# A change to a kernel

A Trainium2 kernel in raw Bass. Each change is traced through the code before it is run; then its result is given, and at the end why.

## The inputs

From the reference program:

~~~python
kernel_name = 'mk_decoder_preln_d4_seqx_r4_7c845e'
~~~

The reference program's inputs, by name, type and shape:

~~~text
x: float32 [16, 128, 256]
ctx_1024: float32 [16, 128, 256]
mask_BxS2_bf1: bool [16, 128]
mask_BxSxS2_bk0: bool [16, 128, 128]
L0_attn_Wq: float32 [256, 256]
L0_attn_Wk: float32 [256, 256]
L0_attn_Wv: float32 [256, 256]
L0_attn_Wp: float32 [256, 256]
L0_attn_bp: float32 [256]
L0_xattn_Wq: float32 [256, 256]
L0_xattn_bq: float32 [256]
L0_xattn_Wk: float32 [256, 256]
L0_xattn_bk: float32 [256]
L0_xattn_Wv: float32 [256, 256]
L0_xattn_bv: float32 [256]
L0_xattn_Wo: float32 [256, 256]
L0_xattn_bo: float32 [256]
L0_ffn_router_w: float32 [8, 256]
L0_ffn_w_gate: float32 [8, 512, 256]
L0_ffn_w_up: float32 [8, 512, 256]
L0_ffn_w_down: float32 [8, 256, 512]
L1_attn_qkv_w: float32 [768, 256]
L1_attn_o_w: float32 [256, 256]
L1_attn_norm1_w: float32 [256]
L1_attn_norm2_w: float32 [256]
L1_attn_in_w: float32 [64, 256]
L1_attn_out_w: float32 [256, 64]
L1_attn_A_log: float32 [64, 16]
L1_attn_Bp_w: float32 [16, 64]
L1_attn_Cp_w: float32 [16, 64]
L1_attn_dt_w: float32 [64, 64]
L1_attn_dt_b: float32 [64]
L1_attn_gate_w: float32 [64, 256]
L1_xattn_Wq: float32 [256, 256]
L1_xattn_Wkv: float32 [512, 256]
L1_xattn_Wo: float32 [256, 256]
L1_xattn_nbias: float32 [1]
L1_ffn_shared_gate: float32 [512, 256]
L1_ffn_shared_up: float32 [512, 256]
L1_ffn_shared_down: float32 [256, 512]
L1_ffn_gate_w: float32 [8, 256, 512]
L1_ffn_up_w: float32 [8, 256, 512]
L1_ffn_down_w: float32 [8, 512, 256]
L1_ffn_router_w: float32 [8, 256]
L1_ffn_routing_bias: float32 [8]
L2_attn_Wq: float32 [256, 1024]
L2_attn_Wk: float32 [256, 1024]
L2_attn_Wv: float32 [256, 1024]
L2_attn_Wo: float32 [1024, 256]
L2_attn_bo: float32 [256]
L2_ffn_W1: float32 [256, 1024]
L2_ffn_b1: float32 [1024]
L2_ffn_quantum_phases: float32 [1024]
L2_ffn_quantum_weights_real: float32 [1024]
L2_ffn_quantum_weights_imag: float32 [1024]
L2_ffn_W2: float32 [1024, 256]
L2_ffn_b2: float32 [256]
L3_attn_Wq: float32 [256, 256]
L3_attn_bq: float32 [256]
L3_attn_Wk: float32 [2, 256, 256]
L3_attn_bk: float32 [2, 256]
L3_attn_Wv: float32 [2, 256, 256]
L3_attn_bv: float32 [2, 256]
L3_attn_Wo: float32 [256, 256]
L3_attn_bo: float32 [256]
L3_attn_ln_g: float32 [256]
L3_attn_ln_b: float32 [256]
L3_xattn_Wq: float32 [256, 1024]
L3_xattn_Wk: float32 [256, 1024]
L3_xattn_Wv: float32 [256, 1024]
L3_xattn_Wk_ip: float32 [256, 1024]
L3_xattn_Wv_ip: float32 [256, 1024]
L3_xattn_Wk_ap: float32 [256, 1024]
L3_xattn_Wv_ap: float32 [256, 1024]
L3_xattn_Wo: float32 [1024, 256]
L3_xattn_bo: float32 [256]
L3_xattn_rel_k: float32 [33, 64]
L3_xattn_rel_v: float32 [33, 64]
L3_xattn_alpha: float32 []
L3_xattn_beta: float32 []
L3_ffn_W1: float32 [1024, 256]
L3_ffn_b1: float32 [1024]
L3_ffn_W2: float32 [256, 1024]
L3_ffn_b2: float32 [256]
~~~

## The kernel

This version passes the check below. Parts that the changes do not touch are left out, as marked.

~~~python
from contextlib import ExitStack
import numpy as np
import concourse.bass as bass
from concourse import mybir
ALU = mybir.AluOpType
ACT = mybir.ActivationFunctionType
AX = mybir.AxisListType
F32 = mybir.dt.float32
BF16 = mybir.dt.bfloat16
F16 = mybir.dt.float16
F32R = mybir.dt.float32r
U8 = mybir.dt.uint8
U32 = mybir.dt.uint32
P = 128
NB = 16
D = 256
DC = D // P
H = 16
HD = D // H
HC = H // DC
GB = 4
NG = NB // GB
GT = GB * P
# ... lines 24 to 26 left out
        self.eng, self.sem, self.n, self.base = eng, sem, 0, None
# ... lines 28 to 37 left out
        self.before, self.per, self.n = self.n, per, 0
# ... lines 39 to 48 left out
    def sb(self, name, shape, dt=F32):
        return self.ctx.enter_context(self.nc.sbuf_tensor(f"{self.tag}_{name}", shape, dt))
    def ps(self, name, shape, dt=F32):
        return self.ctx.enter_context(self.nc.psum_tensor(f"{self.tag}_{name}", shape, dt))
    def sem(self, name):
        self.sems.append(self.nc.alloc_semaphore(name=f"{self.tag}_{name}"))
        return self.sems[-1]
# ... lines 56 to 119 left out
def setup(nc, G, A):
    R = Region(nc, "setup")
    s_load, s_step, s_pool = [R.sem(f"x{g}_loaded") for g in range(NG)], R.sem("dve_step"), R.sem("pool_step")
# ... lines 123 to 125 left out
    def _(sp):
        for g in range(NG):
            sp.dma_start(G.x[:, g * GB * D:(g + 1) * GB * D].rearrange("p (b d) -> p b d", b=GB),
                         A["x"][g * GB:(g + 1) * GB].rearrange("b p d -> p b d")).then_inc(s_load[g], 16)
        for dst, src, sem in G.ahead:
# ... lines 131 to 156 left out
    def _(dve):
        step = Step(dve, s_step)
        for g in range(NG):
# ... lines 160 to 163 left out
    R = Region(nc, "finish")
# ... lines 165 to 176 left out
def transposed_attention(nc, G, A, tag, kind, w, cross=False, out_bias=False):
# ... lines 178 to 186 left out
    R = Region(nc, tag)
# ... lines 188 to 193 left out
    xn, xnT = ([R.sb(f"{n}{i}", [P, D]) for i in range(2)] for n in ("xn", "xnT"))
    qk, bd = ([R.sb(f"{n}{i}", [P, 2 * D]) for i in range(2)] for n in ("qk", "bd"))
    V = [R.sb(f"V{i}", [P, 2 * D]) for i in range(4)]
# ... lines 197 to 222 left out
        for dst, src, sem in loads:
# ... lines 224 to 266 left out
    def _(pe):
        pe.wait_ge(loaded, NL)
        def transpose_x(b):
# ... lines 270 to 272 left out
            for c in range(DC):
                ins = nc.tensor.transpose(psXV[:, c * P:(c + 1) * P], xn[b % 2][:, c * P:(c + 1) * P], G.ident[:, :])
# ... lines 275 to 306 left out
        def weigh_values(b):
# ... lines 308 to 314 left out
            for part in range(2):
                for c in range(DC):
                    for e in range(2):
                        for r in range(4):
                            h = 8 * c + 2 * r + e
                            pos = heads(c, r) + e
                            PT = PTa[b % 2] if r < 2 else PTb[b % 2]
# ... lines 322 to 346 left out
    def _(act):
# ... lines 348 to 352 left out
        def normalise(b):
            if b >= 2:
                act.wait_ge(xt_done, b - 1)
            nc.scalar.activation(xn[b % 2][:, :], G.x[:, b * D:(b + 1) * D], ACT.Identity, scale=rstd[:, b:b + 1],
# ... lines 357 to 388 left out
        def square(b, half):
            act.wait_ge((pa_raw, pb_raw)[half], b + 1)
            PT = (PTa, PTb)[half][b % 2][:, :]
# ... lines 392 to 416 left out
    def _(dve):
        step = Step(dve, s_step)
        def normalise(b):
            if b >= 2:
                dve.wait_ge(xt_done, b - 1)
            nc.vector.tensor_scalar(xn[b % 2][:, :], G.x[:, b * D:(b + 1) * D], G.mv[:, b * 2:b * 2 + 1], rstd[:, b:b + 1],
# ... lines 423 to 496 left out
def softmax_attention(nc, G, A, tag, kind, w, normed="layer", cross=False, biased=False, out_bias=False, saved=None, ahead=()):
# ... lines 498 to 507 left out
    R = Region(nc, tag)
    st6 = R.sb("st6", [P, 6 * NB])
    mask2 = R.sb("mask2", [P, 2])
    xn, xnT, oT = ([R.sb(f"{n}{i}", [P, D]) for i in range(2)] for n in ("xn", "xnT", "oT"))
    qk, bd = ([R.sb(f"{n}{i}", [P, 2 * D]) for i in range(2)] for n in ("qk", "bd"))
    NV = 5
    V = [R.sb(f"V{i}", [P, 2 * D]) for i in range(NV)]
# ... lines 515 to 545 left out
        for dst, src, sem in loads:
# ... lines 547 to 583 left out
    def _(pe):
        pe.wait_ge(loaded, NL)
        def transpose_x(b):
# ... lines 587 to 589 left out
            for c in range(DC):
                ins = nc.tensor.transpose(psXV[:, c * P:(c + 1) * P], xn[b % 2][:, c * P:(c + 1) * P], G.ident[:, :])
# ... lines 592 to 758 left out
    def _(dve):
# ... lines 760 to 767 left out
        def normalise(b):
# ... lines 769 to 771 left out
            if normed == "layer":
                nc.vector.tensor_scalar(xn[b % 2][:, :], xb, G.mv[:, b * 2:b * 2 + 1], rstd[:, b:b + 1],
                                        ALU.subtract, ALU.mult).then_inc(xn_ready, 1)
            else:
                dve.wait_ge(layer_ready, b + 1)
                nc.vector.tensor_scalar(xn[b % 2][:, :], xb, G.rrms[:, b:b + 1], None, ALU.mult).then_inc(xn_ready, 1)
# ... lines 778 to 907 left out
def normalised_transpose(nc, G, tag, xT, router=None, logits=None, router_bias=None, loads=(), loaded=None):
    T, NPAIR, NBUF = NB * P, NB // 2, 4
    R = Region(nc, tag)
    rstd = G.rstd
    s_step = R.sem("dve_step")
    xn = [R.sb(f"xn{i}", [P, 2 * D]) for i in range(NBUF)]
# ... lines 914 to 933 left out
    def _(dve):
        step = Step(dve, s_step)
        for n in range(NPAIR):
# ... lines 937 to 940 left out
            for i in range(2):
                b = 2 * n + i
                ins = nc.vector.tensor_scalar(xn[n % NBUF][:, i * D:(i + 1) * D], G.x[:, b * D:(b + 1) * D], G.mv[:, 2 * b:2 * b + 1],
# ... lines 944 to 950 left out
    def _(pe):
# ... lines 952 to 962 left out
        for n in range(NPAIR):
# ... lines 964 to 966 left out
            for i in range(2):
                for c in range(DC):
                    last = nc.tensor.transpose(psX[n % NBUF][:, (c * 2 + i) * P:(c * 2 + i + 1) * P],
                                               xn[n % NBUF][:, i * D + c * P:i * D + (c + 1) * P], G.ident[:, :])
# ... lines 971 to 987 left out
IN3 = H * 64
SEG_ROWS = [sum(SEG[:s]) * NB for s in range(3)]
KEY_UNITS = [(s, j) for s in range(3) for j in range(IN3 // P)]
VALUE_TILES = [(s, r0, min(P, NB * SEG[s] - r0)) for s in range(3) for r0 in range(0, NB * SEG[s], P)]
E, F = 8, 512
FC = F // P
WE = 2 * DC * F + FC * D
NT = (2 * NB * P - E) // P + E
def experts(nc, G, A, tag, softmax_router, shared, keys=False, values=()):
    NS = NB if shared else 0
    n_experts = E + (1 if shared else 0)
    TK = NB * P
    R = Region(nc, tag)
    W = R.sb("W", [P, n_experts * WE])
    xn = R.sb("xn", [P, NB * D])
    NXT = NB if shared else 2
    xT = R.sb("xT", [P, NXT * D])
    rw = R.sb("rw", [P, DC * E])
    rb = R.sb("rb", [P, E]) if tag + "_rbias" in A else None
    rstd = G.rstd
    prob, t1, t2, oh1, oh2, hot, slot, first, counts = (R.sb(n, [P, NB * E]) for n in (
        "prob", "t1", "t2", "oh1", "oh2", "hot", "slot", "first", "counts"))
    m1, m2, key, w1, w2 = (R.sb(n, [P, NB]) for n in ("m1", "m2", "key", "w1", "w2"))
    NC = 2 * NB
    slots, tile_at = R.sb("slots", [P, NC]), R.sb("tile_at", [P, NC])
    tile_of, place_of, choice_no = (R.sb(n, [P, NC], BF16) for n in ("tile_of", "place_of", "choice_no"))
    place_no, tile_no = R.sb("place_no", [P, P], BF16), R.sb("tile_no", [P, NT], BF16)
    row_no, held, entry, source = R.sb("row_no", [P, 1]), R.sb("held", [P, NT]), R.sb("entry", [P, NT]), R.sb("source", [P, NT], U32)
    order, tiles, ends, base = (R.sb(n, [P, E]) for n in ("order", "tiles", "ends", "base"))
    cum, full, past_end = R.sb("cum", [P, 64]), R.sb("full", [P, E * NB]), R.sb("past_end", [P, NT * (E - 1)])
    which, offset = R.sb("which", [P, NT]), R.sb("offset", [P, NT], mybir.dt.int32)
    onesf = R.sb("ones", [P, P])
    st6 = R.sb("st6", [P, 6 * NB])
    NX, NY = 4, 4
    rows_in_out = R.sb("rows_in_out", [P, (NX + NY) * D])
    X = [rows_in_out[:, i * D:(i + 1) * D] for i in range(NX)]
    Y = [rows_in_out[:, (NX + i) * D:(NX + i + 1) * D] for i in range(NY)]
    scratch = xn[:, :].bitcast(BF16)
    places, marks, in_tile = scratch[:, 0:NC * P], scratch[:, NC * P:NC * (P + 2 * NT)], scratch[:, NC * (P + 2 * NT):NC * (P + 3 * NT)]
    dest, spare, below = R.sb("dest", [P, NT], U32), R.sb("spare", [P, NT]), R.sb("below", [P, 1])
    results = W[:, 2 * NB * D * (2 if keys else 1):2 * NB * D * (3 if keys else 2)]
    XT = [R.sb(f"XT{i}", [P, D]) for i in range(2)]
    work = R.sb("work", [P, 4 * F])
    sg, h = ([work[:, (2 * k + i) * F:(2 * k + i + 1) * F] for i in range(2)] for k in range(2))
    hT = [R.sb(f"hT{i}", [P, F]) for i in range(2)]
    psG, psU, psH, psY = (R.ps(n, [P, 512]) for n in ("psG", "psU", "psH", "psY"))
    psX, psR, psC = [R.ps(f"psX{i}", [P, 512]) for i in range(2)], R.ps("psR", [P, 512]), R.ps("psC", [P, 512])
    r_loaded, w_loaded, shared_loaded = R.sem("router_loaded"), R.sem("weights_loaded"), R.sem("shared_weights_loaded")
    std_ready, xn_ready, xt_done, xT_ready, r_done = (R.sem(n) for n in ("std_ready", "xn_ready", "xT_done", "xT_ready", "router_done"))
    const_ready, shifted, e_ready, chosen, c_done, offset_ready = (R.sem(n) for n in (
        "constants_ready", "logits_shifted", "prob_ready", "chosen", "counts_done", "offsets_ready"))
    rows_stored, marked, table_done, indices_ready = (R.sem(n) for n in ("rows_stored", "slots_marked", "slot_table_done", "indices_ready"))
    x_loaded = [R.sem(f"X{i}_loaded") for i in range(NX)]
    xt2_done, XT_ready = R.sem("XT_done"), R.sem("XT_ready")
    g_done, sg_ready, u_done, h_ready, ht_done, hT_ready, y_done, y_ready, x_ready = (R.sem(n) for n in (
        "gate_done", "silu_ready", "up_done", "h_ready", "hT_done", "hT_ready", "y_done", "y_ready", "x_ready"))
    y_stored = [R.sem(f"Y{i}_stored") for i in range(NY)]
    fetched = [R.sem(f"results{g}_fetched") for g in range(NG)]
    s_step = R.sem("dve_step")
# ... lines 1047 to 1057 stand in the diff
        Vs = [W[:, (3 * keys * GB + i) * IN3:(3 * keys * GB + i + 1) * IN3] for i in range(2)]
        value_tiles = [t for t in VALUE_TILES if t[0] in values]
        vw_loaded, vv_done, vv_taken = (R.sem(n) for n in ("value_weights_loaded", "values_done", "values_taken"))
        vv_stored = [R.sem(f"values{i}_stored") for i in range(2)]
    block = R.block()
    NR = 16 * (2 if rb is not None else 1)
    NALL = NS + NT
    def key_half(n):
        return G.KD[n // 2].rearrange("p (b h m) -> p b h m", b=GB, h=2)[:, :, n % 2, :]
    @block.sync
    def _(sp):
        sp.dma_start(rw[:, :], A[tag + "_router"]).then_inc(r_loaded, 16)
        if rb is not None:
            sp.dma_start(rb[:, :], A[tag + "_rbias"]).then_inc(r_loaded, 16)
        if keys:
            for s, n in enumerate(("", "_ip", "_ap")):
                sp.dma_start(wk[s][:, :], A["l3x_Wk" + n]).then_inc(kw_loaded, 16)
        if shared:
            sp.dma_start(W[:, E * WE:(E + 1) * WE], A[tag + "_w"][E]).then_inc(shared_loaded, 16)
        for e in range(E):
            sp.dma_start(W[:, e * WE:(e + 1) * WE], A[tag + "_w"][e]).then_inc(w_loaded, 16)
# ... lines 1079 to 1085 stand in the diff
                sp.dma_start(wv[g], A["l3x_Wv" + ("", "_ip", "_ap")[g]]).then_inc(vw_loaded, 16)
        if values and not keys:
            sp.wait_ge(xt_done, NB)
            sp.wait_ge(rows_stored, 16 * NG)
            sp.wait_ge(u_done, NS)
            load_values()
        if keys:
            if values:
                sp.wait_ge(y_ready, NT)
# ... lines 1095 to 1102 stand in the diff
                sp.dma_start(G.VD[SEG_ROWS[s] + r0:SEG_ROWS[s] + r0 + m, :], Vs[n % 2][0:m, :]).then_inc(vv_stored[n % 2], 16)
            for i in range(2):
                sp.wait_ge(vv_stored[i], 16 * ((len(value_tiles) + 1 - i) // 2))
        sp.wait_ge(r_loaded, NR)
        sp.wait_ge(w_loaded, 16 * E)
        if shared:
            sp.wait_ge(shared_loaded, 16)
        sp.wait_ge(rows_stored, 16 * NG)
        for i in range(NX):
            sp.wait_ge(x_loaded[i], 16 * len(range(i, NT, NX)))
        for g in range(NG):
            sp.wait_ge(fetched[g], 32)
    @block.gpsimd
    def _(pool):
        for e in range(E):
            nc.gpsimd.memset(order[:, e:e + 1], float(E - e)).then_inc(const_ready, 1)
        nc.gpsimd.memset(onesf[:, :], 1.0).then_inc(const_ready, 1)
        nc.gpsimd.memset(first[:, :], 1.0).then_inc(const_ready, 1)
        pool.wait_ge(const_ready, E + 2)
        nc.gpsimd.memset(first[:, :].rearrange("p (e b) -> p e b", e=E)[:, :, 0:1], 0.0).then_inc(const_ready, 1)
        for k in range(NC):
            nc.gpsimd.memset(choice_no[:, k:k + 1], float(k)).then_inc(const_ready, 1)
        pool.wait_ge(rows_stored, 16 * NG)
        pool.wait_ge(indices_ready, 1)
# ... lines 1127 to 1143 stand in the diff
            for i in range(2):
                r0 = 1 + i * TK + g * GT
                o = (2 * g + i) * GB * D
                nc.gpsimd.dma_start(results[:, o:o + GB * D].rearrange("p (b d) -> p b d", d=D),
                                    G.YT[r0:r0 + GT, :].rearrange("(b p) d -> p b d", p=P)).then_inc(fetched[g], 16)
    @block.tensor
    def _(pe):
        def xT_of(b, c):
            o = (b % NXT) * D + c * P
            return xT[:, o:o + P]
        def transpose_x(b):
            pe.wait_ge(xn_ready, b + 1)
            if b >= 2:
                pe.wait_ge(xT_ready, b - 1)
            for c in range(DC):
                ins = nc.tensor.transpose(psX[b % 2][:, c * P:(c + 1) * P], xn[:, b * D + c * P:b * D + (c + 1) * P], G.ident[:, :])
            ins.then_inc(xt_done, 1)
        def route(b):
            if b == 0:
                pe.wait_ge(r_loaded, NR)
            pe.wait_ge(xT_ready, b + 1)
            for c in range(DC):
                ins = nc.tensor.matmul(psR[:, b * E:(b + 1) * E], xT_of(b, c), rw[:, c * E:(c + 1) * E], start=(c == 0), stop=(c == DC - 1))
            ins.then_inc(r_done, 1)
        transpose_x(0)
        for b in range(NB):
# ... lines 1170 to 1177 left out
        def slot_table():
            for k in range(NC):
                if k % (NC // 2) == 0:
                    pe.wait_ge(marked, 1 + k // (NC // 2))
                ins = nc.tensor.matmul(psC[:, 0:2 * NT], places[:, k * P:(k + 1) * P], marks[:, k * 2 * NT:(k + 1) * 2 * NT],
                                       start=(k == 0), stop=(k == NC - 1))
            ins.then_inc(table_done, 1)
        def transpose_rows(k):
            pe.wait_ge(x_loaded[k % NX], 16 * (k // NX + 1))
            if k >= 2:
                pe.wait_ge(XT_ready, k - 1)
            for c in range(DC):
                ins = nc.tensor.transpose(psX[k % 2][:, c * P:(c + 1) * P], X[k % NX][:, c * P:(c + 1) * P], G.ident[:, :])
            ins.then_inc(xt2_done, 1)
        def rows_of(n, c):
            if n < NS:
                return xT_of(n, c)
            return XT[(n - NS) % 2][:, c * P:(c + 1) * P]
        def weights(n, o, size):
            return W[:, E * WE + o:E * WE + o + size] if n < NS else W[:, bass.ds(offsets[n - NS] + o, size)]
        def gate(n):
# ... lines 1199 to 1202 left out
            for c in range(DC):
                ins = nc.tensor.matmul(psG[:, :], rows_of(n, c), weights(n, c * F, F), start=(c == 0), stop=(c == DC - 1))
            ins.then_inc(g_done, 1)
        def up(n):
            if n >= 1:
                pe.wait_ge(h_ready, n)
            for c in range(DC):
                ins = nc.tensor.matmul(psU[:, :], rows_of(n, c), weights(n, DC * F + c * F, F), start=(c == 0), stop=(c == DC - 1))
# ... lines 1211 to 1218 left out
        def down(n):
# ... lines 1220 to 1222 left out
            for j in range(FC):
                ins = nc.tensor.matmul(psY[:, 0:D], hT[n % 2][:, j * P:(j + 1) * P], weights(n, 2 * DC * F + j * D, D),
                                       start=(j == 0), stop=(j == FC - 1))
            ins.then_inc(y_done, 1)
        if shared:
# ... lines 1228 to 1234 left out
        def key_unit(n):
# ... lines 1236 to 1238 left out
            for c in range(DC):
                o = (c * NB + g * GB) * P
                ins = nc.tensor.matmul((psG, psU, psH, psY)[n % 4][:, 0:GB * SEG[s]], wk[s][:, c * IN3 + j * P:c * IN3 + (j + 1) * P],
                                       G.ctxT[:, o:o + GT].rearrange("p (b k) -> p b k", b=GB)[:, :, SEG0[s]:SEG0[s] + SEG[s]],
                                       start=(c == 0), stop=(c == DC - 1))
            ins.then_inc(kk_done, 1)
        if keys:
            pe.wait_ge(kw_loaded, 16 * 3)
            for n in range(10):
                key_unit(n)
            count()
            for n in range(10, 40):
                key_unit(n)
            slot_table()
            for n in range(40, EARLY * HU):
                key_unit(n)
            pe.wait_ge(kk_taken, EARLY * HU)
        for n in range(NALL + 1):
            if n == max(NS - 2, 0):
                for k in range(min(2, NT)):
                    if n + k >= NS:
                        transpose_rows(k)
            if n < NALL:
                if n >= NS:
                    route_tiles(n)
                gate(n)
            if n >= 1:
                transpose_h(n - 1)
            if n < NALL:
# ... lines 1268 to 1274 stand in the diff
            if n >= 1:
                down(n - 1)
        def banks_free():
            pe.wait_ge(sg_ready, NALL)
            pe.wait_ge(h_ready, NALL)
            pe.wait_ge(hT_ready, NALL)
            pe.wait_ge(XT_ready, NT)
            pe.wait_ge(y_ready, NT)
        if keys:
            banks_free()
            for n in range(EARLY * HU, len(units)):
                key_unit(n)
            pe.wait_ge(kk_taken, len(units))
        if values:
            banks_free()
            pe.wait_ge(vw_loaded, 16 * (1 + len(values)))
            for n, (s, r0, m) in enumerate(value_tiles):
                past(pe, vv_taken, 2 * (n - 1))
                for q in range(2):
                    for c in range(DC):
                        o = c * NB * P + SEG_ROWS[s] + r0
                        ins = nc.tensor.matmul((psG, psU, psH, psY)[2 * (n % 2) + q][0:m, :], ck[:, o:o + m],
                                               wv[s][:, c * IN3 + q * 512:c * IN3 + (q + 1) * 512], start=(c == 0), stop=(c == DC - 1))
                    ins.then_inc(vv_done, 1)
    @block.scalar
    def _(act):
        late_roots(nc, G, std_ready)
        for b in range(NB):
            act.wait_ge(xt_done, b + 1)
            if b >= NXT:
                act.wait_ge(r_done, b - NXT + 1)
            nc.scalar.activation(xT[:, (b % NXT) * D:(b % NXT + 1) * D], psX[b % 2][:, 0:D], ACT.Copy).then_inc(xT_ready, 1)
            if b % GB == GB - 1:
                act.wait_ge(xn_ready, b + 1)
                g = b // GB
                nc.scalar.dma_start(G.XN[g * GT:(g + 1) * GT, :].rearrange("(b p) d -> p b d", p=P),
                                    xn[:, g * GB * D:(g + 1) * GB * D].rearrange("p (b d) -> p b d", d=D)).then_inc(rows_stored, 16)
        act.wait_ge(shifted, 1)
        nc.scalar.activation(prob[:, :], prob[:, :], ACT.Exp if softmax_router else ACT.Sigmoid).then_inc(e_ready, 1)
        def silu(n):
            act.wait_ge(g_done, n + 1)
            if n >= 2:
                act.wait_ge(h_ready, n - 1)
            nc.scalar.activation(sg[n % 2], psG[:, :], ACT.Silu).then_inc(sg_ready, 1)
        def take_hT(n):
            act.wait_ge(ht_done, n + 1)
            if n >= 2:
                act.wait_ge(y_done, n - 1)
            nc.scalar.activation(hT[n % 2][:, :], psH[:, :], ACT.Copy).then_inc(hT_ready, 1)
        def take_rows(k):
            act.wait_ge(xt2_done, k + 1)
            if k >= 2:
                act.wait_ge(u_done, NS + k - 1)
# ... lines 1328 to 1335 stand in the diff
        if keys:
            for n in range(EARLY * HU):
                take_keys(n)
# ... lines 1339 to 1350 stand in the diff
            if n >= 1:
                take_hT(n - 1)
            if n + 2 < NALL and n + 2 >= max(NS, 2):
                take_rows(n + 2 - NS)
        if keys:
            act.wait_ge(y_done, NALL)
            for n in range(EARLY * HU, len(units)):
                take_keys(n)
        if values:
            act.wait_ge(y_done, NALL)
            for n, (s, r0, m) in enumerate(value_tiles):
                past(act, vv_stored[n % 2], 16 * (n // 2))
                for q in range(2):
                    act.wait_ge(vv_done, 2 * n + q + 1)
                    nc.scalar.activation(Vs[n % 2][0:m, q * 512:(q + 1) * 512], (psG, psU, psH, psY)[2 * (n % 2) + q][0:m, :], ACT.Copy)\
                        .then_inc(vv_taken, 1)
    @block.vector
    def _(dve):
        step = Step(dve, s_step)
        wide3 = [P, NB, E]
        def by_token(t):
            return t[:, :].rearrange("p (b e) -> p b e", e=E)
        def by_expert(t):
            return t[:, :].rearrange("p (e b) -> p e b", e=E)
        def wide(t):
            return t[:, :].unsqueeze(2).to_broadcast(wide3)
        for b in range(NB):
            if b == HEAD // 2:
                late_inverse(nc, G, dve, step, std_ready)
                step.do(nc.vector.memset(cum[:, :], 1.0))
                step.do(nc.vector.tensor_tensor_scan(which[:, :], cum[:, 0:NT], cum[:, 0:NT], -1.0, ALU.mult, ALU.add))
            nc.vector.tensor_scalar(xn[:, b * D:(b + 1) * D], G.x[:, b * D:(b + 1) * D], G.mv[:, 2 * b:2 * b + 1], rstd[:, b:b + 1],
# ... lines 1383 to 1404 left out
            step.do(nc.vector.tensor_reduce(mx[:, :], src, AX.X, ALU.max))
            step.do(nc.vector.tensor_tensor(tmp, src, wide(mx), ALU.is_equal))
            step.do(nc.vector.tensor_tensor(tmp, tmp, order[:, :].unsqueeze(1).to_broadcast(wide3), ALU.mult))
            step.do(nc.vector.tensor_reduce(key[:, :], tmp, AX.X, ALU.max))
            step.do(nc.vector.tensor_tensor(by_token(hot_), tmp, wide(key), ALU.is_equal))
        best(p3, m1, oh1)
        step.do(nc.vector.scalar_tensor_tensor(t2[:, :], oh1[:, :], -2.0, prob[:, :], ALU.mult, ALU.add))
        best(by_token(t2), m2, oh2)
        nc.vector.tensor_tensor(hot[:, :], oh1[:, :], oh2[:, :], ALU.add).then_inc(chosen, 1)
        step.do(nc.vector.tensor_tensor(key[:, :], m1[:, :], m2[:, :], ALU.add))
        step.do(nc.vector.reciprocal(key[:, :], key[:, :]))
        step.sig(nc.vector.tensor_tensor(w1[:, :], m1[:, :], key[:, :], ALU.mult))
        step.sig(nc.vector.tensor_tensor(w2[:, :], m2[:, :], key[:, :], ALU.mult))
        def product(n):
            dve.wait_ge(sg_ready, n + 1)
            dve.wait_ge(u_done, n + 1)
            if n >= 2:
                dve.wait_ge(ht_done, n - 1)
            nc.vector.tensor_tensor(h[n % 2], sg[n % 2], psU[:, :], ALU.mult).then_inc(h_ready, 1)
        def take_y(n):
            dve.wait_ge(y_done, n + 1)
            if n < NS:
                xb = G.x[:, n * D:(n + 1) * D]
                nc.vector.tensor_tensor(xb, xb, psY[:, 0:D], ALU.add).then_inc(x_ready, 1)
            else:
                k = n - NS
# ... lines 1431 to 1437 stand in the diff
            total = psC[:, NB * E:2 * NB * E].rearrange("p (b e) -> p e b", e=E)
            hot3 = hot[:, :].rearrange("p (b e) -> p e b", e=E)
            step.sig(nc.vector.tensor_copy(by_expert(t1), total))
            step.do(nc.vector.tensor_tensor(by_expert(slot), within, hot3, ALU.subtract))
            step.do(nc.vector.tensor_tensor_scan(counts[:, :], first[:, :], t1[:, :], 0.0, ALU.mult, ALU.add))
            step.sig(nc.vector.tensor_tensor(slot[:, :], slot[:, :], t1[:, :], ALU.subtract))
            step.do(nc.vector.tensor_scalar(key[:, :], which[:, 0:NB], float(P), None, ALU.mult))
            step.do(nc.vector.tensor_tensor(by_expert(full), by_expert(counts)[:, :, NB - 1:NB].to_broadcast([P, E, NB]),
                                            key[:, :].unsqueeze(1).to_broadcast([P, E, NB]), ALU.is_gt))
            step.sig(nc.vector.tensor_tensor(slot[:, :], slot[:, :], counts[:, :], ALU.add))
            step.do(nc.vector.tensor_reduce(tiles[:, :], by_expert(full), AX.X, ALU.add))
# ... lines 1449 to 1454 stand in the diff
            step.do(nc.vector.tensor_tensor(by_token(t2), by_token(oh2), slot3, ALU.mult))
            step.sig(nc.vector.tensor_reduce(slots[:, 0:NB], by_token(t1), AX.X, ALU.add))
            step.do(nc.vector.tensor_reduce(slots[:, NB:], by_token(t2), AX.X, ALU.add))
            step.do(nc.vector.tensor_scalar(tile_at[:, :], slots[:, :], 1.0 / P, 0.5 / P - 0.5, ALU.mult, ALU.add))
            step.do(nc.vector.tensor_scalar(tile_at[:, :], tile_at[:, :], MAGIC, None, ALU.add))
            step.do(nc.vector.tensor_scalar(tile_of[:, :], tile_at[:, :], -MAGIC, None, ALU.add))
            step.do(nc.vector.scalar_tensor_tensor(place_of[:, :], tile_of[:, :], -float(P), slots[:, :], ALU.mult, ALU.add))
        def mark_tiles():
            shape = [P, NC, NT]
            own = in_tile[:, :].rearrange("p (k t) -> p k t", t=NT)
            two = marks[:, :].rearrange("p (k i t) -> p i k t", i=2, t=NT)
            dve.wait_ge(rows_stored, 16 * NG)
            dve.wait_ge(xt_done, NB)
            step.do(nc.vector.tensor_tensor(own, tile_no[:, :].unsqueeze(1).to_broadcast(shape), tile_of[:, :].unsqueeze(2).to_broadcast(shape),
                                            ALU.is_equal))
            step.sig(nc.vector.tensor_scalar(two[:, 0], own, row_no[:, 0:1], None, ALU.mult))
            step.sig(nc.vector.tensor_tensor(two[:, 1], own, choice_no[:, :].unsqueeze(2).to_broadcast(shape), ALU.mult))
        def mark_places(half):
            ks = slice(half * NC // 2, (half + 1) * NC // 2)
            shape = [P, NC // 2, P]
            step.do(nc.vector.tensor_tensor(places[:, half * NC * P // 2:(half + 1) * NC * P // 2].rearrange("p (k i) -> p k i", i=P),
                                            place_no[:, :].unsqueeze(1).to_broadcast(shape),
                                            place_of[:, ks].unsqueeze(2).to_broadcast(shape), ALU.is_equal))
            nc.vector.memset(G.pad[:, 5:6], 0.0).then_inc(marked, 1)
        def find_rows():
            dve.wait_ge(table_done, 1)
            step.do(nc.vector.tensor_copy(held[:, :], psC[:, 0:NT]))
            step.do(nc.vector.scalar_tensor_tensor(entry[:, :], psC[:, NT:2 * NT], float(P), held[:, :], ALU.mult, ALU.add))
            step.sig(nc.vector.scalar_tensor_tensor(spare[:, :], entry[:, :], 0.0, spare[:, :], ALU.is_equal, ALU.mult))
            step.do(nc.vector.tensor_scalar(held[:, :], entry[:, :], TK + 0.5, -float(TK), ALU.is_gt, ALU.mult))
            step.do(nc.vector.tensor_tensor(held[:, :], held[:, :], entry[:, :], ALU.add))
            step.sig(nc.vector.tensor_tensor(dest[:, :], spare[:, :], entry[:, :], ALU.add))
            step.do(nc.vector.tensor_scalar(source[:, :], held[:, :], -1.0, 0.0, ALU.add, ALU.max))
            nc.vector.memset(G.pad[:, 6:7], 0.0).then_inc(indices_ready, 1)
        def find_offsets():
            past3 = past_end[:, :].rearrange("p (t e) -> p t e", e=E - 1)
            step.do(nc.vector.tensor_tensor(past3, which[:, :].unsqueeze(2).to_broadcast([P, NT, E - 1]),
                                            ends[:, 0:E - 1].unsqueeze(1).to_broadcast([P, NT, E - 1]), ALU.is_ge))
# ... lines 1493 to 1516 stand in the diff
                take_y(n - 1)
            elif n == 0:
                product(0)
            else:
                take_y(n - 1)
        for b in range(NB):
            g, t = divmod(b, GB)
            dve.wait_ge(fetched[g], 32)
            xb = G.x[:, b * D:(b + 1) * D]
            for i, w in enumerate((w1, w2)):
                y = results[:, ((2 * g + i) * GB + t) * D:((2 * g + i) * GB + t + 1) * D]
                if NS + 2 * b + i > 0:
                    dve.wait_ge(x_ready, NS + 2 * b + i)
                nc.vector.scalar_tensor_tensor(xb, y, w[:, b:b + 1], xb, ALU.mult, ALU.add).then_inc(x_ready, 1)
            if b >= 1:
                step.sig(nc.vector.bn_stats(out=st6[:, (b - 1) * 6:b * 6], in_=G.x[:, (b - 1) * D:b * D]))
        dve.wait_ge(x_ready, NS + 2 * NB)
        step.do(nc.vector.bn_stats(out=st6[:, b * 6:(b + 1) * 6], in_=G.x[:, b * D:(b + 1) * D]))
        for b in range(NB):
            step.sig(nc.vector.bn_aggr(out=G.mv[:, b * 2:b * 2 + 2], in_=st6[:, b * 6:(b + 1) * 6]))
        step.wait()
    R.close()
RMS_EPS = 1.1920929e-07
SC, ST = 64, 16
def scan_loads(nc, G, A):
# ... lines 1542 to 1544 left out
def selective_scan(nc, G, A, saved):
# ... lines 1546 to 1554 left out
    R = Region(nc, "scan")
    Am = R.sb("Am", [P, ST])
    ms, rt, eps = R.sb("ms", [P, NB]), R.sb("rt", [P, NB]), R.sb("eps", [P, 1])
    xn, hT, zg, u = ([R.sb(f"{n}{i}", [P, size]) for i in range(2)] for n, size in (
        ("xn", 2 * D), ("hT", 2 * D), ("zg", 2 * P), ("u", ST * P)))
# ... lines 1560 to 1585 left out
        for dst, src, sem in loads:
# ... lines 1587 to 1609 left out
    def _(pe):
        pe.wait_ge(loaded, NL)
        def transpose_x(p):
            pe.wait_ge(xn_ready, p + 1)
            past(pe, hT_ready, p)
            for c in range(DC):
                for i in range(2):
                    ins = nc.tensor.transpose(psX[:, (c * 2 + i) * P:(c * 2 + i + 1) * P], xn[p % 2][:, i * D + c * P:i * D + (c + 1) * P],
                                              G.ident[:, :])
            ins.then_inc(xT_done, 1)
        def project(p):
            pe.wait_ge(hT_ready, p + 1)
            past(pe, abs_ready, p)
            for k, w in enumerate((inw, gatew)):
                for i in range(2):
                    for c in range(DC):
                        ins = nc.tensor.matmul(psZ[i * SC:(i + 1) * SC, k * P:(k + 1) * P], w[:, c * SC:(c + 1) * SC],
                                               hT[p % 2][:, (c * 2 + i) * P:(c * 2 + i + 1) * P], start=(c == 0), stop=(c == DC - 1))
# ... lines 1628 to 1675 left out
    def _(act):
# ... lines 1677 to 1681 left out
        def normalise(p):
            past(act, xT_done, p - 1)
            for i in range(2):
                b = 2 * p + i
                ins = nc.scalar.activation(xn[p % 2][:, i * D:(i + 1) * D], G.x[:, b * D:(b + 1) * D], ACT.Copy, scale=G.rrms[:, b:b + 1])
# ... lines 1687 to 1689 left out
        for p in range(NP2):
            act.wait_ge(xT_done, p + 1)
            past(act, z_done, p - 1)
            for c in range(DC):
                ins = nc.scalar.activation(hT[p % 2][:, c * D:(c + 1) * D], psX[:, c * D:(c + 1) * D], ACT.Copy, scale=nw[:, c:c + 1])
# ... lines 1695 to 1805 left out
    R = Region(nc, "l1a")
# ... lines 1807 to 1810 left out
def wide_attention(nc, G, A):
    W = 64
    IN = H * W
# ... lines 1814 to 1816 left out
    R = Region(nc, "l2a")
# ... lines 1818 to 1821 left out
    xn = [R.sb(f"xn{i}", [P, 2 * D]) for i in range(2)]
    xh, xl = ([R.sb(f"{n}{i}", [P, DC * T2], F32R) for i in range(2)] for n in ("x_high", "x_low"))
    qk = [R.sb(f"qk{i}", [P, IC * 2 * T2]) for i in range(2)]
    V = [R.sb(f"V{i}", [P, IN]) for i in range(2)]
# ... lines 1826 to 1875 left out
    def _(pe):
        def transpose_x(p):
# ... lines 1878 to 1881 left out
            for c in range(DC):
                for i in range(2):
                    ins = nc.tensor.transpose(psB[0][:, c * T2 + i * P:c * T2 + (i + 1) * P], xn[p % 2][:, i * D + c * P:i * D + (c + 1) * P],
# ... lines 1885 to 1917 left out
        def scores(b):
            q = qk[b // 2 % 2]
            for u in range(2):
# ... lines 1921 to 1926 left out
                for h in range(8 * u, 8 * u + 8):
                    r, o = (h % 2) * W, (h // 2) * 2 * T2 + b % 2 * P
                    ins = nc.tensor.matmul(psS[:, col(h):col(h) + P], q[r:r + W, o:o + P], q[r:r + W, o + T2:o + T2 + P],
# ... lines 1930 to 1936 left out
        def weigh_values(b, u):
# ... lines 1938 to 1942 left out
            for l in range(4):
                for i in range(2):
                    h = 8 * u + 2 * l + i
                    ins = nc.tensor.matmul(psB[2 + u][i * W:(i + 1) * W, l * P:(l + 1) * P], V[b % 2][:, h * W:(h + 1) * W],
# ... lines 1947 to 1990 left out
    def _(act):
# ... lines 1992 to 2009 left out
        def exps(b, u):
            act.wait_ge(shifted, 2 * b + u + 1)
            part = Pn[b % 2][:, u * 1024:(u + 1) * 1024]
            nc.scalar.activation(part, part, ACT.Exp, scale=W ** -0.5).then_inc(e_ready, 1)
# ... lines 2014 to 2047 left out
    def _(dve):
# ... lines 2049 to 2051 left out
        def normalise(p):
            past(dve, xt_done, p - 1)
            for i in range(2):
                b = 2 * p + i
                ins = nc.vector.tensor_scalar(xn[p % 2][:, i * D:(i + 1) * D], G.x[:, b * D:(b + 1) * D], G.mv[:, 2 * b:2 * b + 1],
# ... lines 2057 to 2143 left out
def memory_attention_and_ffn(nc, G, A):
    SCALE = 0.4 * 0.6
    F = 1024
    FC = F // P
    INV = 1.0 / TWO_PI
    NQ, T2 = NB // 2, 2 * P
    NK = NG * FC
    R = Region(nc, "l2xf")
    ctx = R.sb("ctx", [P, NB * D])
    w1, w2, b2 = R.sb("w1", [P, DC * F]), R.sb("w2", [P, FC * D]), R.sb("b2", [P, D])
# ... lines 2154 to 2157 left out
    xn, xT, Pn, PT = ring("xn", 2, 2 * D), ring("xT", 2, DC * T2), ring("Pn", 2, T2), ring("PT", 2, T2)
# ... lines 2159 to 2182 left out
    FIRST = {4 * q - 12 if q > 1 else q - 8: q for q in range(NQ)}
    STEPS = range(-8, NK + DOWN + 2)
    def pair_at(k, lag):
        return FIRST.get(k - lag)
    def group_at(k, j):
        g, r = divmod(k - j + FC, FC)
        return g if r == 0 and 0 <= g < NG else None
# ... lines 2190 to 2200 left out
        for dst, src, sem in G.ahead:
            sp.dma_start(dst, src).then_inc(sem, 16)
    @block.tensor
    def _(pe):
        def transpose_x(q):
# ... lines 2206 to 2210 left out
            for c in range(DC):
                for i in range(2):
                    ins = nc.tensor.transpose(ps[:, c * T2 + i * P:c * T2 + (i + 1) * P], xn[q % 2][:, i * D + c * P:i * D + (c + 1) * P],
# ... lines 2214 to 2250 left out
        def up(n):
# ... lines 2252 to 2256 left out
            for c in range(DC):
                ins = nc.tensor.matmul(psH[n % 3][:, :], w1[:, c * F + j * P:c * F + (j + 1) * P], xmT[g % 2][:, c * GT:(c + 1) * GT],
# ... lines 2259 to 2378 left out
    def _(dve):
        step = Step(dve, s_step)
        def normalise(q):
            past(dve, xt_done, q - 1)
            for i in range(2):
                b = 2 * q + i
                ins = nc.vector.tensor_scalar(xn[q % 2][:, i * D:(i + 1) * D], G.x[:, b * D:(b + 1) * D], G.mv[:, 2 * b:2 * b + 1],
# ... lines 2386 to 2505 left out
    R = Region(nc, "l3a")
    R.w, R.bias3, R.bias_v = R.sb("w", [P, DC * 5 * D]), R.sb("bias3", [3, 3 * D]), R.sb("bias_v", [P, 2 * D])
    R.wo, R.bo, R.g, R.bt = R.sb("wo", [P, DC * D]), R.sb("bo", [P, D]), R.sb("ln_g", [P, DC]), R.sb("ln_b", [P, DC])
    R.loaded = R.sem("weights_loaded")
    R.loads = [(t[:, :], A["l3a_" + n], R.loaded) for t, n in (
        (R.w, "w"), (R.bias3, "bias3"), (R.bias_v, "bias_v"), (R.wo, "Wo"), (R.bo, "bo"), (R.g, "g"), (R.bt, "b"))]
    R.part = [R.sb(f"part{i}", [3, 3 * D]) for i in range(3)]
    R.partb, R.b3, R.diag = R.sb("partb", [3, 3 * D], BF16), R.sb("b3", [3, 3 * D], BF16), R.sb("diag", [P, P])
    G.l3a, G.ahead = R, R.loads
def add_identity(nc, G, dve, step, i):
    R = G.l3a
# ... lines 2517 to 2522 left out
    R = G.l3a
# ... lines 2524 to 2527 left out
    R = G.l3a
# ... lines 2529 to 2537 left out
def kernel_attention(nc, G, A):
    NH3 = 3 * H
    STATE_SCALE = 1.0 / P ** 2
    R = G.l3a
# ... lines 2542 to 2545 left out
    xn, xnT, Fq, V, sq, fn = ring("xn", 3, D), ring("xnT", 2, D), ring("F", 4, 3 * D), ring("V", 5, 2 * D), ring("sq", 2, 3 * D), ring("fn", 2, 3 * D)
# ... lines 2547 to 2576 left out
    def _(pe):
        def transpose_x(b):
            pe.wait_ge(xn_ready, b + 1)
            past(pe, q_taken, b - 1)
            for c in range(DC):
                ins = nc.tensor.transpose(psXQ[:, c * P:(c + 1) * P], xn[b % 3][:, c * P:(c + 1) * P], G.ident[:, :])
# ... lines 2583 to 2650 left out
    def _(act):
# ... lines 2652 to 2663 left out
        def squares(b):
# ... lines 2665 to 2667 left out
            nc.scalar.activation(sq[b % 2][:, :], Fq[b % 4][:, :], ACT.Square, bias=G.halves[:, 0:1]).then_inc(sq_ready, 1)
# ... lines 2669 to 2712 left out
    def _(dve):
        step = Step(dve, s_step)
        nc.vector.memset(G.halves[:, :], 0.5).then_inc(s_step, 1)
        step.n += 1
        def normalise(b):
            past(dve, xt_done, b - 2)
            nc.vector.tensor_scalar(xn[b % 3][:, :], G.x[:, b * D:(b + 1) * D], G.mv[:, 2 * b:2 * b + 1], rstd[:, b:b + 1],
# ... lines 2720 to 2808 left out
    R = Region(nc, "l3f_w")
    R.w1q, R.wext, R.wtop, R.sw, R.isw = R.sb("w1q", [P, 2048], BF16), R.sb("wext", [P, 4]), R.sb("wtop", [P, 4]), R.sb("sw", [P, 2]), R.sb("isw", [P, 2])
    R.w = [G.ctxT[:, i * 2048:(i + 1) * 2048] for i in range(2)]
    R.w2q = G.ctxT[:, 0:1024].bitcast(BF16)
    R.loaded, R.wext_ready, R.wtop_ready, R.sw_ready, R.step = (R.sem(n) for n in (
        "w1_loaded", "ranges_ready", "tops_ready", "scales_ready", "pool_step"))
    R.loaded = (R.loaded, R.sem("w2_loaded"))
    G.l3f = R
def quantised_ffn(nc, G, A):
    F = 1024
    FC = F // P
    T = NB * P
    NQ, T2 = NB // 2, 2 * P
    NK = NG * FC
    MAGIC16 = 1536.0
    S = G.l3f
    R = Region(nc, "l3f")
    b1, b2 = R.sb("b1", [P, FC]), R.sb("b2", [P, D])
    xq = R.sb("xq", [P, DC * T], BF16)
    hT = R.sb("hT", [P, NK * GT])
    ht = [R.sb(f"ht{i}", [P, FC * GT], F16) for i in range(2)]
    hq = [R.sb(f"hq{i}", [P, FC * GT], BF16) for i in range(2)]
    xn = [R.sb(f"xn{i}", [P, 2 * D]) for i in range(2)]
# ... lines 2832 to 2857 left out
        sem = table[n % FC]
# ... lines 2859 to 2863 left out
    def h(n):
        return hT[:, n * GT:(n + 1) * GT]
# ... lines 2866 to 2875 left out
    def _(sp):
        sp.dma_start(b1[:, :], A["l3f_b1"]).then_inc(b1_loaded, 16)
        sp.dma_start(b2[:, :], A["l3f_b2"]).then_inc(b2_loaded, 16)
        for g in range(NG - 1):
# ... lines 2880 to 2882 left out
        for b in range((NG - 1) * GB, NB):
            sp.wait_ge(x_ready, b + 1)
            sp.dma_start(A["out"][b], G.x[:, b * D:(b + 1) * D]).then_inc(stored, 16)
        sp.wait_ge(stored, 16 * (NG - 1 + GB))
    @block.gpsimd
    def _(pool):
        step = Step(pool, p_step)
        def normalise(q):
            past(pool, xt_done, q - 1)
            for i in range(2):
                b = 2 * q + i
                ins = nc.gpsimd.tensor_scalar(xn[q % 2][:, i * D:(i + 1) * D], G.x[:, b * D:(b + 1) * D], nmean[:, b:b + 1],
# ... lines 2895 to 2929 left out
    def _(pe):
# ... lines 2931 to 2935 left out
        def transpose_x(q):
            pe.wait_ge(*normalised(q))
            past(pe, xr_ready, q - 1)
            for c in range(DC):
                for i in range(2):
                    ins = nc.tensor.transpose(psX[q % 2][:, c * T2 + i * P:c * T2 + (i + 1) * P], xn[q % 2][:, i * D + c * P:i * D + (c + 1) * P],
                                              G.ident[:, :])
            ins.then_inc(xt_done, 1)
        def up(n):
# ... lines 2945 to 2950 left out
            for c in range(DC):
                ins = nc.tensor.matmul(psH[n % 4][:, :], S.w1q[:, c * F + j * P:c * F + (j + 1) * P], xq[:, c * T + g * GT:c * T + (g + 1) * GT],
# ... lines 2953 to 2968 left out
        for g in range(NG):
# ... lines 2970 to 2974 left out
        for g in range(NG):
            down(g)
    @block.scalar
    def _(act):
# ... lines 2979 to 2993 left out
        for g in range(NG):
# ... lines 2995 to 3004 left out
    def _(dve):
# ... lines 3006 to 3025 left out
        def normalise(q):
            for i in range(2):
                b = 2 * q + i
                ins = nc.vector.tensor_scalar(xn[q % 2][:, i * D:(i + 1) * D], G.x[:, b * D:(b + 1) * D], G.mv[:, 2 * b:2 * b + 1],
# ... lines 3030 to 3066 left out
        for k, (lo, hi) in enumerate(RANGES):
            dve.wait_ge(h_ready, hi)
            chunk = hT[:, lo * GT:hi * GT]
# ... lines 3070 to 3102 left out
        for t in range(GB):
            add((NG - 1) * GB + t)
# ... lines 3105 to 3107 left out
def stream_attention(nc, G, A):
    W, IN, T = 64, H * 64, NB * P
# ... lines 3110 to 3117 left out
    R = Region(nc, "l3x")
    wq, wo, bo = R.sb("wq", [P, DC * IN]), R.sb("wo", [P, IC * D]), R.sb("bo", [P, D])
    rk, rva, rvb, rve = R.sb("rel_k", [P, BAND + 1]), R.sb("rel_v_here", [P, W]), R.sb("rel_v_next", [P, W]), R.sb("rel_v_end", [P, P])
# ... lines 3121 to 3130 left out
    K, V = [R.sb(f"K{i}", [P, IN]) for i in range(2)], [R.sb(f"V{i}", [P, IN]) for i in range(2)]
# ... lines 3132 to 3134 left out
    PT = [R.sb(f"PT{i}", [P, HH * P]) for i in range(2)]
# ... lines 3136 to 3164 left out
    def rows(half):
        return slice(half * W, (half + 1) * W)
# ... lines 3167 to 3237 left out
    def _(pe):
# ... lines 3239 to 3294 left out
        def weigh(n):
# ... lines 3296 to 3301 left out
            for l in range(4):
                j = 4 * jj + l
                for half in range(2):
                    h = 2 * j + half
                    nc.tensor.matmul(psO[rows(half), l * P:(l + 1) * P], V[b % 2][:, h * W:(h + 1) * W],
# ... lines 3307 to 3338 left out
    def _(act):
# ... lines 3340 to 3356 left out
        def exps(n):
            act.wait_ge(shifted, 3 * (n + 1))
            nc.scalar.activation(Pn[n % NP][:, :], Pn[n % NP][:, :], ACT.Exp, scale=W ** -0.5).then_inc(e_ready, 1)
# ... lines 3360 to 3449 left out
    def _(dve):
# ... lines 3451 to 3457 left out
        for q in range(4):
            at = slice(q * BAND, (q + 1) * BAND)
            step.sig(nc.vector.tensor_tensor(steps[at, q * W:(q + 1) * W], rva[at, :], rvb[at, :], ALU.subtract))
# ... lines 3461 to 3534 left out
SUBLAYERS = {
    "l0a": lambda nc, G, A: transposed_attention(nc, G, A, "l0a", "linear", "l0a_", out_bias=True),
    "l0x": lambda nc, G, A: softmax_attention(nc, G, A, "l0x", "masked", "l0x_", cross=True, biased=True, out_bias=True),
    "l0f": lambda nc, G, A: experts(nc, G, A, "l0f", True, False, keys=True, values=(2,)),
# ... lines 3539 to 3648 left out
def program(nc, A):
    G = Shared()
    with ExitStack() as ctx:
        def sb(name, shape, dt=F32):
            return ctx.enter_context(nc.sbuf_tensor(name, shape, dt))
# ... lines 3654 to 3661 left out
        G.halves = sb("halves", [P, 1])
# ... lines 3663 to 3667 left out
        G.YT = nc.dram_tensor("results_by_token", (1 + 2 * NB * P + NT * P, D), F32, kind="Internal").ap()
        G.KD = nc.dram_tensor("keys", (4, P, 4 * H * 64), F32, kind="Internal").ap()
# ... lines 3670 to 3693 left out
~~~

## The check

Each version is built for the chip and then run in the instruction-level simulator with its race detector on. The run must end, and the outputs must be finite and agree with the reference within bounds. A version can fail by a data race, a semaphore race, a deadlock, NaN or inf, wrong values, a read of memory that it has not written, or a refusal by the build. The simulator fills memory that was never written with NaN and refuses most reads of bytes that still belong to an earlier tile.

## Change 1, to the kernel above

~~~diff
--- before.py
+++ after.py
@@ -1047,11 +1047,11 @@
     if keys:
         wk = [R.sb(f"wk{s}", [P, DC * IN3]) for s in range(3)]
         HU, EARLY = len(KEY_UNITS) // 2, 2 * (NG - 1)
-        halves = [(rows_in_out[:, 0:GB * IN3 // 2], work[:, :])[n % 2] if n < EARLY else W[:, (n - EARLY) * GB * IN3 // 2:(n - EARLY + 1) * GB * IN3 // 2]
+        halves = [(rows_in_out[:, 0:GB * IN3 // 2], work[:, :], xn[:, NB * D - GB * IN3 // 2:])[n % 3] if n < EARLY else W[:, (n - EARLY) * GB * IN3 // 2:(n - EARLY + 1) * GB * IN3 // 2]
                   for n in range(2 * NG)]
         units = [(n, s, j) for n in range(2 * NG) for s, j in KEY_UNITS if j // (IN3 // P // 2) == n % 2]
         kw_loaded, kk_done, kk_taken = R.sem("key_weights_loaded"), R.sem("keys_done"), R.sem("keys_taken")
-        kk_stored = [R.sem(f"keys{i}_stored") for i in range(2)]
+        kk_stored = [R.sem(f"keys{i}_stored") for i in range(3)]
     if values:
         ck = W[:, GB * IN3:2 * GB * IN3] if keys else xn[:, 0:NB * D]
         wv = {g: W[:, 2 * GB * IN3:2 * GB * IN3 + DC * IN3] if keys else xT[:, g * DC * IN3:(g + 1) * DC * IN3] for g in values}
@@ -1079,7 +1079,7 @@
         def store_keys(n):
             sp.wait_ge(kk_taken, (n + 1) * HU)
             half = key_half(n)
-            sp.dma_start(half, halves[n].rearrange("p (b m) -> p b m", b=GB)).then_inc(kk_stored[n % 2], 16)
+            sp.dma_start(half, halves[n].rearrange("p (b m) -> p b m", b=GB)).then_inc(kk_stored[n % 3], 16)
         def load_values():
             sp.dma_start(ck[:, :], A["ctx_packed"]).then_inc(vw_loaded, 16)
             for g in values:
@@ -1095,8 +1095,8 @@
                 load_values()
             for n in range(EARLY, 2 * NG):
                 store_keys(n)
-            for i in range(2):
-                sp.wait_ge(kk_stored[i], 16 * NG)
+            for i in range(3):
+                sp.wait_ge(kk_stored[i], 16 * len(range(i, 2 * NG, 3)))
         if values:
             for n, (s, r0, m) in enumerate(value_tiles):
                 sp.wait_ge(vv_taken, 2 * (n + 1))
@@ -1127,17 +1127,17 @@
         def gather(k):
             past(pool, xt2_done, k - NX + 1)
             if keys and k == 0:
-                pool.wait_ge(kk_stored[0], 16 * EARLY // 2)
+                pool.wait_ge(kk_stored[0], 16 * EARLY // 3)
             nc.gpsimd.indirect_dma_start(X[k % NX][:, :], None, G.XN[:, :], bass.IndirectOffsetOnAxis(source[:, k:k + 1], 0))\
                 .then_inc(x_loaded[k % NX], 16)
         for k in range(NX):
             gather(k)
         for k in range(NT):
+            if k + NX < NT:
+                gather(k + NX)
             pool.wait_ge(y_ready, k + 1)
             nc.gpsimd.indirect_dma_start(G.YT[:, :], bass.IndirectOffsetOnAxis(dest[:, k:k + 1], 0), Y[k % NY][:, :], None)\
                 .then_inc(y_stored[k % NY], 16)
-            if k + NX < NT:
-                gather(k + NX)
         for i in range(NY):
             pool.wait_ge(y_stored[i], 16 * len(range(i, NT, NY)))
         for g in range(NG):
@@ -1268,7 +1268,7 @@
                 up(n)
             if shared and n == 0:
                 count()
-            if shared and n == 3:
+            if shared and n == 8:
                 slot_table()
             if NS <= n + 2 < NALL:
                 transpose_rows(n + 2 - NS)
@@ -1328,8 +1328,10 @@
             nc.scalar.activation(XT[k % 2][:, :], psX[k % 2][:, 0:D], ACT.Copy).then_inc(XT_ready, 1)
         def take_keys(n):
             half, s, j = units[n]
-            if n % HU == 0 and half >= 2:
-                act.wait_ge(kk_stored[half % 2], 16 * (half // 2))
+            if n % HU == 0 and half == 2:
+                act.wait_ge(rows_stored, 16 * NG)
+            if n % HU == 0 and 3 <= half < EARLY:
+                act.wait_ge(kk_stored[half % 3], 16 * (half // 3))
             act.wait_ge(kk_done, n + 1)
             nc.scalar.activation(halves[half].rearrange("p (b j k) -> p j b k", b=GB, k=P)[:, j % (IN3 // P // 2), :, SEG0[s]:SEG0[s] + SEG[s]],
                                  (psG, psU, psH, psY)[n % 4][:, 0:GB * SEG[s]].rearrange("p (b k) -> p b k", b=GB), ACT.Copy).then_inc(kk_taken, 1)
@@ -1339,12 +1341,12 @@
                 if n % HU == HU - 1:
                     half = n // HU
                     act.wait_ge(kk_taken, n + 1)
-                    nc.scalar.dma_start(key_half(half), halves[half].rearrange("p (b m) -> p b m", b=GB)).then_inc(kk_stored[half % 2], 16)
+                    nc.scalar.dma_start(key_half(half), halves[half].rearrange("p (b m) -> p b m", b=GB)).then_inc(kk_stored[half % 3], 16)
         if not shared:
             take_rows(0)
             take_rows(1)
         if keys:
-            act.wait_ge(kk_stored[1], 16 * EARLY // 2)
+            act.wait_ge(kk_stored[1], 16 * EARLY // 3)
         for n in range(NALL + 1):
             if n < NALL:
                 silu(n)
@@ -1431,7 +1433,7 @@
                 if k >= NY:
                     dve.wait_ge(y_stored[k % NY], 16 * (k // NY))
                 nc.vector.tensor_copy(Y[k % NY][:, :], psY[:, 0:D]).then_inc(y_ready, 1)
-        def find_slots():
+        def start_slots():
             dve.wait_ge(c_done, 1)
             dve.wait_ge(chosen, 1)
             within = psC[:, 0:NB * E].rearrange("p (b e) -> p e b", e=E)
@@ -1449,6 +1451,7 @@
             step.do(nc.vector.tensor_tensor_scan(ends[:, :], cum[:, 0:E], tiles[:, :], 0.0, ALU.mult, ALU.add))
             step.do(nc.vector.tensor_tensor(base[:, :], ends[:, :], tiles[:, :], ALU.subtract))
             step.do(nc.vector.tensor_scalar(base[:, :], base[:, :], float(P), None, ALU.mult))
+        def find_slots():
             step.do(nc.vector.tensor_tensor(by_expert(slot), by_expert(slot), base[:, :].unsqueeze(2).to_broadcast([P, E, NB]), ALU.add))
             slot3 = slot[:, :].rearrange("p (e b) -> p b e", e=E)
             step.sig(nc.vector.tensor_tensor(by_token(t1), by_token(oh1), slot3, ALU.mult))
@@ -1493,24 +1496,27 @@
             step.do(nc.vector.tensor_reduce(which[:, :], past3, AX.X, ALU.add))
             step.do(nc.vector.tensor_scalar(which[:, :], which[:, :], float(WE), None, ALU.mult))
             nc.vector.tensor_copy(offset[:, :], which[:, :]).then_inc(offset_ready, 1)
-        if shared:
-            product(0)
+        def shared_tile(n):
+            if shared:
+                product(n)
+                if n >= 1:
+                    take_y(n - 1)
+        shared_tile(0)
+        start_slots()
+        shared_tile(1)
         find_slots()
-        if shared:
-            product(1)
-            take_y(0)
+        for n in range(2, 6):
+            shared_tile(n)
         mark_tiles()
+        shared_tile(6)
         mark_places(0)
-        if shared:
-            product(2)
-            take_y(1)
+        shared_tile(7)
         mark_places(1)
-        if shared:
-            product(3)
-            take_y(2)
+        shared_tile(8)
+        shared_tile(9)
         find_rows()
         find_offsets()
-        FIRST = 4 if shared else 0
+        FIRST = 10 if shared else 0
         for n in range(FIRST, NALL + 1):
             if n >= 1 and n < NALL:
                 product(n)
~~~

### Trace

1. Hunks in order.
- 1047: `halves[n]` for `n < EARLY` goes from a ring of two to a ring of three. The new member is `xn[:, NB * D - GB * IN3 // 2:]`, and `kk_stored` grows to 3 semaphores.
- 1079: the SP key store counts on `kk_stored[n % 3]`.
- 1095: the final waits cover 3 semaphores.
- 1127: Pool's first gather waits `16 * EARLY // 3`, and `gather(k + NX)` moves ahead of scatter `k`.
- 1268: shared `slot_table()` moves from n == 3 to n == 8.
- 1328: ACT waits `rows_stored` for half 2 and `kk_stored[half % 3]` for halves 3 to 5.
- 1339: the ACT store uses the new index, and ACT's later wait the new count.
- 1431/1449: `find_slots` is split in two.
- 1493: the DVE order changes, with `shared_tile` and `FIRST = 10`.

2. Sizes. NG = 4, so EARLY = 6. IN3 = 1024, so `GB * IN3 // 2` = 2048. KEY_UNITS has 3·8 = 24 entries, so HU = 12. There are 96 units, of which 72 are early. `rows_in_out` is 8·256 = 2048 columns, `work` is 4·512 = 2048, and `xn` is 4096, so the new member is `xn[:, 2048:4096]` in fp32. All three have the same shape. Halves 0 and 3 use `rows_in_out`, 1 and 4 use `work`, and 2 and 5 use the top of `xn`. No SBUF is added.

3. Semaphore totals. `kk_stored[0]` is raised by stores 0, 3, 6, `[1]` by 1, 4, 7, and `[2]` by 2, 5. The final waits are 48, 48, 32, which match `len(range(i, 8, 3))` = 3, 3, 2. Before stores 6 and 7 (SP, after the late units), the early values are 32, 32, 32. The Pool wait of 32 on `[0]` means stores 0 and 3 have landed, so X and Y are free. The ACT wait of 32 on `[1]` frees `work`. Half 3 waits 16 on `[0]`, half 4 waits 16 on `[1]`, half 5 waits 16 on `[2]`. At each wait only one store can have counted, since ACT itself issues the next one later. No mixed count arises.

4. Halves 6 and 7 drop the old wait because of `half < EARLY`. They write `W[:, 0:2048]` and `W[:, 2048:4096]`, once each, after `act.wait_ge(y_done, NALL)`. Nothing of theirs was stored from those bytes before, so the removed wait guarded nothing there.

5. What else lives in the top of `xn`? `scratch = xn[:, :].bitcast(BF16)` gives 8192 columns. NC = 32, and NT = 4088 // 128 + 8 = 39. `places` is 0:4096, which is fp32 columns 0:2048. `marks` is 4096 to 32·(128 + 78) = 6592. `in_tile` is 6592 to 7840. Both `marks` and `in_tile` therefore lie wholly inside `xn[:, 2048:4096]`, the bytes of halves 2 and 5. `l0f` is called with `keys=True` and shared False, so it uses both.

6. Is the write of half 2 ordered with the mark buffers? ACT writes half 2 at units 24 to 35. Its guards are `act.wait_ge(rows_stored, 16 * NG)` and `act.wait_ge(kk_done, n + 1)`. The first covers the XN store's read of the normalised rows. The second is raised by PE, whose printed program is units 0 to 9, `count()`, units 10 to 39, `slot_table()`, units 40 to 71. Only `slot_table` waits on `marked`, after unit 39. So units 24 to 35 need nothing from the DVE's marking.

7. On the other side, without shared tiles DVE runs `start_slots()`, `find_slots()`, `mark_tiles()`, `mark_places(0)`. `start_slots` waits `c_done` 1 and `chosen` 1, and `c_done` comes from `count()` before unit 10. `mark_tiles` waits only `rows_stored` 64 and `xt_done` 16. No DVE line there waits `kk_taken` or `kk_stored[2]`. DVE writes `own` and `two` into the top of `xn` with no order against ACT's copies for units 24 to 35, nor against the ACT-issued DMA which reads half 2.

8. Could an indirect chain close it? `key_unit`'s waits (lines 1236 to 1238) are left out, but they stand on PE and precede `slot_table`; a wait there on `marked` would be a new ordering that no printed line shows. Every printed ACT line between units 24 and 35 waits on `kk_done`, `rows_stored` or `kk_taken`. The Trainium skill's overview says the engines are parallel and ordered only by semaphores. Nothing closes the gap. If ACT is later, half 2 replaces the marks which `slot_table` reads after unit 39; if DVE is later, the stored keys may hold bf16 marks.

9. Half 5 is different. It is written from unit 60, after PE's `slot_table` matmuls, which precede `kk_done` 61 in PE order; the TensorE page says matmuls complete in program order. The marks are dead by then, and `kk_stored[2]` ≥ 16 covers the store of half 2. Only half 2 collides.

10. Gather moved. `gather(k + 4)` waits `xt2_done` ≥ k + 1. PE's transpose of row tile k needs only `x_loaded`, already issued in gather k, and its other needs do not include scatter k. X and Y are disjoint column ranges. No cycle appears.

11. Shared path. At PE n = 8, `slot_table` follows `up(8)` and needs `marked` 2. DVE reaches `mark_places(1)` after `shared_tile(7)`, which needs `u_done` 8 and `y_done` 7, both available by then. `shared_tile(8)` needs `u_done` 9, issued just before `slot_table`. `shared_tile(9)` needs `u_done` 10, which PE gives once the marks exist. `take_y(8)` ends there and FIRST = 10 resumes with product 10 and `take_y(9)`. The first `transpose_rows` is at n = 14, after the table. The values load waits `u_done` 16, past `slot_table`, so `ck` over `xn` is safe.

12. Split of `find_slots`. `base`, `slot` and `ends` are written in `start_slots` and read later on the same engine through `step`; `shared_tile(1)` touches `h`, `G.x` and PSUM only. `t1` and `slot` keep their contents.

13. Weighing. Counts, deadlock risks and shared ordering hold. The one fault is in `l0f`: half 2 of the keys and `marks`/`in_tile` share bytes, written by ACT and DVE (and read by DMA and PE) with no order between ACT's units 24 to 35 and `mark_tiles`. Wrong values would follow on some schedules too, but the race detector should meet the unordered accesses first. The forecast is a data race.

Verdict before the run: it fails with a data race (chance of passing: 4 in 100).

### Result

The version produced NaN or inf.

~~~text
NonfiniteError: l0f_xn has 7 nan elements, 0.004382011217948718%
~~~

## Trying a fix

Steps 5 to 8 found this collision. The 7 elements at 0.004382% make 159744 = 128 * 1248, exactly `in_tile` (NC * NT = 32 * 39) in `l0f_xn`: ACT's fp32 keys of half 2 were read as bf16. DVE marking must wait for half 2's store; delaying that half past `slot_table()` would deadlock.

~~~diff
--- before.py
+++ after.py
@@ -1467,4 +1467,6 @@
             own = in_tile[:, :].rearrange("p (k t) -> p k t", t=NT)
             two = marks[:, :].rearrange("p (k i t) -> p i k t", i=2, t=NT)
+            if keys:
+                dve.wait_ge(kk_stored[2], 16)
             dve.wait_ge(rows_stored, 16 * NG)
             dve.wait_ge(xt_done, NB)
~~~

The first 16 on `kk_stored[2]` puts half 2's copies and its store before `mark_tiles()`. Units 24 to 35 precede `slot_table()`, so no printed wait closes a cycle. Store 5, the next increment, follows that table and therefore this wait; half 5 likewise follows the marks' last use. The shared path is unchanged. The remaining risk is a left-out wait, or another fault that the NaN stop hid. Chance of passing: 88 in 100.

The patched version passed the check.

The pass confirms that waiting for half 2's store is enough; it was not run on a chip. This is a cure, but `mark_tiles` no longer overlaps half 2. Calling `slot_table()` before unit 24 is another place, not run.

1248 columns is the size of `in_tile` and also of one slice of `two`, but no printed line reads such a slice alone. Both lie under half 2, and the message does not name the instruction. "Would deadlock" rests on left-out waits in `key_unit`. The shared path's new order was not tested alone.

## Why change 1 failed

The deciding rule comes from the code: where two engines, or one engine and a DMA that another issued, use aliased bytes and at least one writes, a wait, a chain of waits or a barrier must put the last use of one content before the first write of the next. Before the change no key half lay in `xn`, so `rows_stored` and `xt_done` were all that the marking had to wait for. The Trainium skill's overview calls unsynchronised access to the same memory a real hazard, so a run on a chip could go wrong too: marks or keys corrupted, depending on timing (not run).

The trace in hindsight. Steps 5 to 8 reached the cause. Step 13 went wrong: "the race detector should meet the unordered accesses first" was assumed, with nothing in the code or the skill behind it.

Step 8 followed the overwritten bytes only to `slot_table` and to the stored keys. It did not visit the nearer reader: the `step.do` that writes `own` is followed at once by `tensor_scalar(two[:, 0], own, row_no[:, 0:1], ...)`. Nor did it ask what fp32 key bits mean through `bitcast(BF16)`. A low half-word has an all-ones exponent for about 1 bit pattern in 256, so NaN was a foreseeable reading of corrupted `in_tile`. Step 13 named only wrong values as the alternative. Step 12's list of what `shared_tile(1)` touches leaves out `sg`, which `product` reads; that does not change its conclusion.

The printed `bitcast` and the DVE lines show that NaN was possible; which check would speak first they do not show. The sizes in steps 2 and 5, the semaphore counts in step 3 and the order in step 9 hold. The patched version leaves half 5 where it was and passed. No second fault showed.

To carry over. When a new buffer is laid over a tensor, list every user of that tensor through any view, `bitcast` included, and find what orders each against the new buffer's writers and readers, its stores included. Where fp32 data may be read as bf16, forecast NaN as well as a race.
